# Two graph attention layers with adjacency bias, layer norm and residuals

A Trainium2 kernel in raw Bass, and a series of changes to it. Each change is traced through the code, then its result is given.

The kernel runs 64 graphs of 128 nodes through two attention layers, keeping layer 0's result in the DRAM tensor `x1`. Each engine has its own program of steps (n, g), and one step works on several graphs at different stages: x is loaded for graph 4n+g+7, projected for 4n+g, scored for 4n+g−6, attended for 4n+g−7 and stored for 4n+g−8. Matmul operands are split into high and low float16 parts, and `stack` lays out four part products so that one matmul per head gives the scores; DVE takes row maxima into `top`, pool subtracts them and ACT exponentiates. Buffers alternate between a few slots, and hand-written semaphores, whose counts `Slot` computes from the graph number, order their reuse.

## The inputs

The reference program's inputs, by name, type and shape:

~~~text
x: float32 [64, 128, 384]
adj: float32 [64, 128, 128]
L0_gnn_Wq: float32 [384, 384]
L0_gnn_bq: float32 [384]
L0_gnn_Wk: float32 [384, 384]
L0_gnn_bk: float32 [384]
L0_gnn_Wv: float32 [384, 384]
L0_gnn_bv: float32 [384]
L0_gnn_beta: float32 []
L1_gnn_Wq: float32 [384, 384]
L1_gnn_Wk: float32 [384, 384]
L1_gnn_Wv: float32 [384, 384]
L1_gnn_bv: float32 [384]
L1_gnn_Wo: float32 [384, 384]
L1_gnn_bo: float32 [384]
~~~

## The kernel

This version passes the check below.

~~~python
from contextlib import ExitStack
import numpy as np
import concourse.bass as bass
from concourse import mybir
ALU = mybir.AluOpType
ACT = mybir.ActivationFunctionType
AX_X = mybir.AxisListType.X
F32 = mybir.dt.float32
F16 = mybir.dt.float16
P = 128
HEADS = 12
HD = 32
D = HEADS * HD
KT = D // P
GRAPHS = 64
BG = 4
BLOCKS = GRAPHS // BG
TOK = BG * P
UNIT = 4
UNITS = HEADS // UNIT
FIRST, LAST = range(0, UNITS - 1), range(UNITS - 1, UNITS)
ROWS = P // HD
VW = HD + 1
EPS = 1e-5
WSCALE = 16.0
PSCALE = 1024.0
MASKED = -(2.0**55)
LOWEST = -3.0e38
SCALES = [HD**-0.5 / WSCALE**2, D**-0.5 / WSCALE**2]
BOTH = 2 * BLOCKS
ATTEND = BG + 2
W_Q, W_K, W_V, W_O = range(4)
DMA = 16
class Slot:
    def __init__(self, i, c):
        self.i, self.c = i, c
    def nth(self, k, per=1, offset=0):
        return self.i * (2 * BG * per) + (per * (BG * self.c + k) + offset)
    def block(self, ahead, per=1, offset=0):
        return self.i * (2 * per) + (per * (self.c + ahead) + offset)
    def loaded(self, ahead):
        return (self.i + (self.c + ahead) // 2 + 1) * DMA
    def parity(self, ahead):
        return (self.c + ahead) % 2
def some(value):
    return not isinstance(value, int) or value > 0
def two_layers(nc, x, adj, weights, q_bias, k_bias, v_bias, beta, v1_bias, o_bias, out):
    x1 = nc.dram_tensor("x1", (GRAPHS, P, D), F32, kind="Internal").ap()
    rows_in = [x, x1]
    rows_out = [x1, out]
    with ExitStack() as ctx:
        def sb(name, shape, dt=F32):
            return ctx.enter_context(nc.sbuf_tensor(name, shape, dt))
        def sem(name):
            return ctx.enter_context(nc.semaphore(name))
        def bank(name):
            return ctx.enter_context(nc.psum_tensor(name, [P, 512], F32))
        ident = sb("ident", [P, P])
        w16 = sb("w16", [P, len(weights), 2, KT, D], F16)
        qk_bias = sb("qk_bias", [P, 2, KT])
        v_row = sb("v_row", [P, D])
        res_row = sb("res_row", [P, 2, D])
        beta_col = sb("beta_col", [P, 1])
        half_neg = sb("half_neg", [P, 1])
        xin = sb("xin", [P, 2, BG, D])
        xres = sb("xres", [P, 2, BG, D])
        stats = sb("stats", [P, 2, 6])
        mean_var = sb("mean_var", [P, 2, 2])
        var_eps = sb("var_eps", [P, 2])
        rstd = sb("rstd", [P, 2])
        neg_mean = sb("neg_mean", [P, 2])
        h_rows = sb("h_rows", [P, 2, D])
        hT = sb("hT", [P, 2, 2, KT, TOK], F16)
        qk16 = sb("qk16", [P, 2, 2, KT, TOK], F16)
        stack = sb("stack", [P, 2, 2, HEADS, TOK], F16)
        vals = sb("vals", [P, 2, BG, 2, HEADS, VW], F16)
        vals32 = sb("vals32", [P, 2, D])
        adj_in = sb("adj_in", [P, 2, BG, P])
        bias = sb("bias", [P, 2, BG, P])
        scores = sb("scores", [P, 2, HEADS, P])
        top = sb("top", [P, 2, HEADS])
        probsT = sb("probsT", [P, 2, 2, HEADS, P], F16)
        recip = sb("recip", [P, HEADS])
        zero_top = sb("zero_top", [P, HEADS])
        attn = sb("attn", [P, 2, D])
        attnT = sb("attnT", [P, 2, KT, P], F16)
        y = sb("y", [P, 2, D])
        ps_s = [bank("ps_s0"), bank("ps_s1")]
        ps_t = [bank("ps_t0"), bank("ps_t1")]
        ps_qk = bank("ps_qk")
        ps_v = bank("ps_v")
        ps_o = bank("ps_o")
        ps_turn = bank("ps_turn")
        s_w = [sem(f"s_w{n}") for n in range(3)]
        s_w_hi = sem("s_w_hi")
        s_w_lo = sem("s_w_lo")
        s_small = sem("s_small")
        s_consts = sem("s_consts")
        s_ones = sem("s_ones")
        s_qk_bias = sem("s_qk_bias")
        s_x = [sem(f"s_x{n}") for n in range(2 * BG)]
        s_stats = sem("s_stats")
        s_mean = sem("s_mean")
        s_ln = sem("s_ln")
        s_rstd = sem("s_rstd")
        s_h = sem("s_h")
        s_hT = sem("s_hT")
        s_hT_hi = sem("s_hT_hi")
        s_hT_lo = sem("s_hT_lo")
        s_xres = sem("s_xres")
        s_qk = sem("s_qk")
        s_qk_hi = sem("s_qk_hi")
        s_qk_lo = sem("s_qk_lo")
        s_stack = [[sem(f"s_stack{w}{n}") for n in range(2)] for w in range(2)]
        s_v = sem("s_v")
        s_vals = sem("s_vals")
        s_v_hi = sem("s_v_hi")
        s_v_lo = sem("s_v_lo")
        s_adj = [sem("s_adj0"), sem("s_adj1")]
        s_bias_part = sem("s_bias_part")
        s_bias = sem("s_bias")
        s_s = sem("s_s")
        s_top = sem("s_top")
        s_t = sem("s_t")
        s_probs_hi = sem("s_probs_hi")
        s_probs_lo = sem("s_probs_lo")
        s_shift = sem("s_shift")
        s_exp = sem("s_exp")
        s_o = sem("s_o")
        s_recip = sem("s_recip")
        s_sum = sem("s_sum")
        s_y = sem("s_y")
        s_guard = sem("s_guard")
        s_keep = sem("s_keep")
        s_attn = sem("s_attn")
        s_aT = sem("s_aT")
        s_aT_hi = sem("s_aT_hi")
        s_aT_lo = sem("s_aT_lo")
        s_last = sem("s_last")
        s_out = sem("s_out")
        s_store = [sem("s_store0"), sem("s_store1")]
        def weight(layer, which, part, kt):
            return w16[:, 3 * layer + which, part, kt, :]
        w_stages = [rows.rearrange("p a b -> p (a b)")[:, 0:KT * D]
                    for rows in (scores[:, 0, :, :], scores[:, 1, :, :], xres[:, 1, :, :])]
        w_at = [0, 1, 2, 0, 1, 0, 1]
        w_before = [0, 0, 0, 1, 2, 4, 5]
        def layer_of(n, k):
            return (BG * n + k) // GRAPHS if 0 <= BG * n + k < 2 * GRAPHS else None
        def weights_of_step(n, g):
            if n == -1:
                return range(g, g + 1) if g < 3 else range(0)
            return range(3 + g, 4 + g) if n == 0 else range(0)
        def program(eng, step):
            def slot(s, n):
                for g in range(BG):
                    step(s, n, g)
            slot(Slot(-1, 1), -1)
            for n in range(4):
                slot(Slot(n // 2, n % 2), n)
            with eng.Fori(2, BLOCKS // 2 - 1) as i:
                for c in range(2):
                    slot(Slot(i, c), 4 + c)
            for n in range(BLOCKS - 2, BLOCKS + 4):
                slot(Slot(n // 2, n % 2), n)
            with eng.Fori(BLOCKS // 2 + 2, BLOCKS - 1) as i:
                for c in range(2):
                    slot(Slot(i, c), BLOCKS + 4 + c)
            for n in range(BOTH - 2, BOTH + 2):
                slot(Slot(n // 2, n % 2), n)
        half = TOK // 2
        whole, former, latter = slice(0, TOK), slice(0, half), slice(half, TOK)
        pieces = [((0, whole), (1, former)), ((2, whole), (1, latter)),
                  ((3, whole), (4, former)), ((5, whole), (4, latter))]
        stacked = 4 * ROWS * DMA
        block = ctx.enter_context(nc.Block())
        @block.sync
        def _(sp):
            def value(v):
                return v if isinstance(v, int) else sp.snap(v)
            def load_x(s, n, k):
                q, r = divmod(k, BG)
                layer = layer_of(n, k)
                at = value(s.nth(k, 1, -GRAPHS * layer))
                freed = value(s.nth(k - 2 * BG + 1))
                if layer == 1:
                    stored = value(s.nth(k - r % 2 - GRAPHS, DMA // 2, DMA))
                if some(freed):
                    sp.wait_ge(s_xres, freed)
                    sp.nop(nofuse=True)
                    sp.wait_ge(s_h, freed)
                    sp.nop(nofuse=True)
                if layer == 1:
                    sp.wait_ge(s_store[r % 2], stored)
                    sp.nop(nofuse=True)
                sp.dma_start(xin[:, s.parity(q), r, :], rows_in[layer][at]).then_inc(s_x[BG * s.parity(q) + r], DMA)
            def load_adj(s, n, ahead):
                at = value(s.block(ahead, BG, -GRAPHS * layer_of(n + ahead, 0)))
                freed = value(s.nth(BG * (ahead - 1)))
                if some(freed):
                    sp.wait_ge(s_bias, freed)
                    sp.nop(nofuse=True)
                sp.dma_start(adj_in[:, s.parity(ahead), :, :],
                             adj[bass.ds(at, BG)].rearrange("g n m -> n g m")) \
                    .then_inc(s_adj[s.parity(ahead)], DMA)
            def stack_heads(s, which, ahead):
                split = value(s.nth(BG * ahead + BG // 2 * (which + 1), 2))
                freed = value(s.block(ahead - 1, UNITS * BG))
                sp.wait_ge(s_qk_lo, split)
                sp.nop(nofuse=True)
                if some(freed):
                    sp.wait_ge(s_s, freed)
                    sp.nop(nofuse=True)
                for r in range(4):
                    part = r // 2 if which == 0 else r % 2
                    for j in range(ROWS):
                        sp.dma_start(
                            stack[HD * r:HD * (r + 1), s.parity(ahead), which].rearrange(
                                "d (m j) t -> d m j t", j=ROWS)[:, :, j, :],
                            qk16[HD * j:HD * (j + 1), which, part, :, :]) \
                            .then_inc(s_stack[which][s.parity(ahead)], DMA)
            def load_weight(n):
                if w_before[n] > 0:
                    sp.wait_ge(s_w_lo, w_before[n])
                sp.dma_start(w_stages[w_at[n]].rearrange("p (t n) -> p t n", t=KT),
                             weights[n].rearrange("(t p) n -> p t n", p=P)).then_inc(s_w[w_at[n]], DMA)
            start = Slot(0, 0)
            load_x(start, 0, 0)
            load_weight(0)
            for k in range(1, BG):
                load_x(start, 0, k)
            load_weight(1)
            load_weight(2)
            sp.dma_start(beta_col[:, :], beta.unsqueeze(0).to_broadcast([P, 1])).then_inc(s_small, DMA)
            with nc.allow_non_contiguous_dma(reason="384 biases, once"):
                for n, b in enumerate((q_bias, k_bias)):
                    sp.dma_start(qk_bias[:, n, :], b.rearrange("(m p) -> p m", p=P)).then_inc(s_small, DMA)
            for dst, src in ((v_row[:, :], v1_bias), (res_row[:, 0, :], v_bias), (res_row[:, 1, :], o_bias)):
                sp.dma_start(dst, src.unsqueeze(0).to_broadcast([P, D])).then_inc(s_small, DMA)
            load_adj(start, 0, 0)
            for k in range(BG, 2 * BG):
                load_x(start, 0, k)
            load_adj(start, 0, 1)
            load_weight(3)
            load_weight(4)
            def step(s, n, g):
                if n < 0:
                    return
                if n == 0 and g in (1, 2):
                    load_weight(4 + g)
                if g == 0 and 0 < n <= BOTH:
                    stack_heads(s, 1, -1)
                if g == 2 and n < BOTH:
                    stack_heads(s, 0, 0)
                k = g - 1 + 2 * BG
                if layer_of(n, k) is not None and BG * n + k >= 2 * BG:
                    load_x(s, n, k)
                if g == 0 and 1 <= n < BOTH - 1:
                    load_adj(s, n, 1)
                k = g - ATTEND - 2
                if layer_of(n, k) is not None:
                    layer = layer_of(n, k)
                    at = value(s.nth(k, 1, -GRAPHS * layer))
                    summed = value(s.nth(k + 1))
                    sp.wait_ge(s_sum, summed)
                    sp.nop(nofuse=True)
                    sp.dma_start(rows_out[layer][at], y[:, k % 2, :]).then_inc(s_store[k % 2], DMA)
            program(sp, step)
            for n in range(2):
                sp.wait_ge(s_store[n], DMA * GRAPHS)
                sp.nop(nofuse=True)
        @block.gpsimd
        def _(pool):
            nc.gpsimd.memset(ident[:, :], 1.0).then_inc(s_consts, 1)
            nc.gpsimd.memset(half_neg[:, :], -0.5).then_inc(s_consts, 1)
            pool.wait_ge(s_consts, 2)
            nc.gpsimd.affine_select(out=ident[:, :], in_=ident[:, :], compare_op=ALU.is_equal, fill=0.0,
                                    base=0, pattern=[[1, P]], channel_multiplier=-1).then_inc(s_consts, 1)
            def normaliser(s, k):
                b = k % 2
                pool.wait_ge(s_mean, s.nth(k + 1))
                if some(s.nth(k - 1)):
                    pool.wait_ge(s_h, s.nth(k - 1))
                pool.nop(nofuse=True)
                nc.gpsimd.tensor_scalar(var_eps[:, b:b + 1], mean_var[:, b, 1:2], EPS, 1.0, ALU.add, ALU.mult) \
                    .then_inc(s_ln, 1)
                pool.wait_ge(s_ln, s.nth(k, 2, 1))
                nc.gpsimd.tensor_tensor(rstd[:, b:b + 1], var_eps[:, b:b + 1], half_neg[:, :], ALU.pow) \
                    .then_inc(s_ln, 1)
                pool.wait_ge(s_ln, s.nth(k, 2, 2))
                pool.nop(nofuse=True)
                nc.gpsimd.tensor_scalar(neg_mean[:, b:b + 1], mean_var[:, b, 0:1], rstd[:, b:b + 1], -1.0,
                                        ALU.mult, ALU.mult).then_inc(s_rstd, 1)
            def make_bias(s, layer, g):
                b = s.parity(0)
                if g == 0:
                    pool.wait_ge(s_adj[b], s.loaded(0))
                if some(s.nth(g + 1 - 2 * BG)):
                    pool.wait_ge(s_top, s.nth(g + 1 - 2 * BG, UNITS))
                pool.nop(nofuse=True)
                a, o = adj_in[:, b, g], bias[:, b, g]
                if layer == 0:
                    nc.gpsimd.tensor_scalar(o, a, 0.0, MASKED, ALU.is_le, ALU.mult).then_inc(s_bias_part, 1)
                    nc.gpsimd.tensor_scalar(a, a, beta_col[:, 0:1], 0.0, ALU.mult, ALU.add).then_inc(s_bias_part, 1)
                    pool.wait_ge(s_bias_part, s.nth(g + 1, 2))
                    nc.gpsimd.tensor_tensor(o, o, a, ALU.add).then_inc(s_bias, 1)
                else:
                    nc.gpsimd.tensor_scalar(o, a, 2.0 / SCALES[1], 0.0, ALU.mult, ALU.add).then_inc(s_bias, 1)
            def residual(s, n, k):
                q, r = divmod(k, BG)
                pool.wait_ge(s_x[BG * s.parity(q) + r], s.loaded(q))
                if some(s.nth(k - 2 * BG + 1)):
                    pool.wait_ge(s_sum, s.nth(k - 2 * BG + 1))
                nc.gpsimd.tensor_tensor(xres[:, s.parity(q), r, :], xin[:, s.parity(q), r, :],
                                        res_row[:, layer_of(n, k), :], ALU.add).then_inc(s_xres, 1)
            normaliser(Slot(0, 0), 0)
            pool.wait_ge(s_small, 6 * DMA)
            nc.gpsimd.tensor_scalar(beta_col[:, :], beta_col[:, :], 1.0 / SCALES[0], 0.0, ALU.mult, ALU.add) \
                .then_inc(s_consts, 1)
            pool.wait_ge(s_consts, 4)
            def shift(s, k, units):
                pool.wait_ge(s_top, s.nth(k, UNITS, units.stop))
                heads = slice(UNIT * units.start, UNIT * units.stop)
                t = scores[:, k % 2, heads]
                nc.gpsimd.tensor_tensor(
                    t, t, top[:, k % 2, heads].unsqueeze(2).to_broadcast([P, heads.stop - heads.start, P]),
                    ALU.subtract).then_inc(s_shift, 1)
            def add_residual(s, n, k):
                q, r = divmod(k, BG)
                if layer_of(n, k) == 0:
                    pool.wait_ge(s_y, s.nth(k + 1))
                else:
                    pool.wait_ge(s_out, s.nth(k - GRAPHS + 1))
                nc.gpsimd.tensor_tensor(y[:, k % 2, :], y[:, k % 2, :], xres[:, s.parity(q), r, :], ALU.add) \
                    .then_inc(s_sum, 1)
            def step(s, n, g):
                if layer_of(n, g - ATTEND - 2) == 0:
                    add_residual(s, n, g - ATTEND - 2)
                attends = layer_of(n, g - ATTEND) is not None
                if attends:
                    shift(s, g - ATTEND, FIRST)
                if layer_of(n, g + BG + 1) is not None:
                    normaliser(s, g + BG + 1)
                if attends:
                    shift(s, g - ATTEND, LAST)
                if n == 1 and g == 1:
                    pool.wait_ge(s_w_lo, 3)
                if layer_of(n, g - 1) is not None:
                    residual(s, n, g - 1)
                if 0 <= n < BOTH:
                    make_bias(s, layer_of(n, 0), g)
                if layer_of(n, g - ATTEND - 2) == 1:
                    add_residual(s, n, g - ATTEND - 2)
                if 0 <= n < BOTH:
                    if layer_of(n, 0) == 1:
                        pool.wait_ge(s_v_hi, s.nth(g + 1))
                        nc.gpsimd.tensor_tensor(vals[:, s.parity(0), g, 1, :, 0:HD],
                                                vals32[:, g % 2, :].rearrange("p (h d) -> p h d", h=HEADS),
                                                vals[:, s.parity(0), g, 0, :, 0:HD], ALU.subtract) \
                            .then_inc(s_v_lo, 1)
            program(pool, step)
        @block.scalar
        def _(act):
            def weight_high(n):
                act.wait_ge(s_w[w_at[n]], DMA * w_at[:n + 1].count(w_at[n]))
                nc.scalar.activation(w16[:, n, 0, :, :].rearrange("p t n -> p (t n)"), w_stages[w_at[n]], ACT.Copy,
                                     scale=WSCALE).then_inc(s_w_hi, 1)
            def probs_high(s, k, u):
                act.wait_ge(s_t, s.nth(k, UNITS, u + 1))
                if u == 0 and some(s.nth(k - 1)):
                    act.wait_ge(s_o, s.nth(k - 1))
                nc.scalar.activation(
                    probsT[:, k % 2, 0, UNIT * u:UNIT * (u + 1), :].rearrange("p h k -> p (h k)"),
                    ps_t[(UNITS * k + u) % 2][:, :], ACT.Copy, scale=PSCALE).then_inc(s_probs_hi, 1)
            def exponentials(s, k, units):
                part = 1 if units is FIRST else 2
                act.wait_ge(s_shift, s.nth(k, 2, part))
                t = scores[:, k % 2, UNIT * units.start:UNIT * units.stop]
                nc.scalar.activation(t, t, ACT.Exp).then_inc(s_exp, 1)
            def qk_high(s, n, g, j):
                tile, tokens = pieces[g][j]
                which, m = divmod(tile, KT)
                act.wait_ge(s_qk, s.nth(g, 2, j + 1))
                if m == 0 and some(s.block(0)):
                    act.wait_ge(s_stack[which][s.parity(-1)], s.loaded(-1) * (stacked // DMA))
                dst, src = qk16[:, which, 0, m, tokens], ps_qk[:, tokens]
                if layer_of(n, 0) == 0:
                    nc.scalar.activation(dst, src, ACT.Identity, bias=qk_bias[:, which, m:m + 1]) \
                        .then_inc(s_qk_hi, 1)
                else:
                    nc.scalar.activation(dst, src, ACT.Copy).then_inc(s_qk_hi, 1)
            act.wait_ge(s_qk_bias, 2)
            def step(s, n, g):
                projects = 0 <= n < BOTH
                now, lagged, late = (layer_of(n, g - ATTEND - lag) for lag in range(3))
                k = g + BG
                if layer_of(n, k) is not None:
                    q, r = divmod(k, BG)
                    act.wait_ge(s_rstd, s.nth(k + 1))
                    if some(s.nth(k - 1)):
                        act.wait_ge(s_hT, s.nth(k - 1))
                    b = k % 2
                    nc.scalar.activation(h_rows[:, b, :], xin[:, s.parity(q), r, :], ACT.Identity,
                                         bias=neg_mean[:, b:b + 1], scale=rstd[:, b:b + 1]).then_inc(s_h, 1)
                if lagged is not None:
                    for u in FIRST:
                        probs_high(s, g - ATTEND - 1, u)
                if projects:
                    qk_high(s, n, g, 0)
                k = g - ATTEND - 2
                if late == 1:
                    act.wait_ge(s_aT, s.nth(k, 1, 1 - GRAPHS))
                    nc.scalar.activation(attnT[:, 0, :, :],
                                         ps_turn[:, 0:D].rearrange("p (t k) -> p t k", t=KT), ACT.Copy) \
                        .then_inc(s_aT_hi, 1)
                if lagged is not None:
                    for u in LAST:
                        probs_high(s, g - ATTEND - 1, u)
                if now is not None:
                    exponentials(s, g - ATTEND, FIRST)
                if projects:
                    layer = layer_of(n, 0)
                    act.wait_ge(s_vals if layer else s_v, s.nth(g + 1))
                    if layer_of(n, g - 2 * BG) is not None:
                        act.wait_ge(s_o, s.nth(g - 2 * BG + 1))
                    src = vals32[:, g % 2, :] if layer else ps_v[:, 0:D]
                    nc.scalar.activation(vals[:, s.parity(0), g, 0, :, 0:HD],
                                         src.rearrange("p (h d) -> p h d", h=HEADS), ACT.Copy).then_inc(s_v_hi, 1)
                k = g - ATTEND - 2
                if late == 1:
                    act.wait_ge(s_last, s.nth(k - GRAPHS + 1))
                    act.wait_ge(s_store[k % 2], s.nth(k - k % 2, DMA // 2))
                    nc.scalar.activation(y[:, k % 2, :], ps_o[:, 0:D], ACT.Copy, scale=1.0 / WSCALE).then_inc(s_out, 1)
                k = g + BG
                if layer_of(n, k) is not None:
                    q, r = divmod(k, BG)
                    act.wait_ge(s_hT, s.nth(k + 1))
                    if g == 0 and n >= 1:
                        act.wait_ge(s_v, s.nth(0))
                    nc.scalar.activation(hT[:, s.parity(q), 0, :, P * r:P * (r + 1)],
                                         ps_turn[:, 0:D].rearrange("p (t k) -> p t k", t=KT), ACT.Relu) \
                        .then_inc(s_hT_hi, 1)
                if projects:
                    qk_high(s, n, g, 1)
                if now is not None:
                    exponentials(s, g - ATTEND, LAST)
                for m in weights_of_step(n, g):
                    weight_high(m)
            program(act, step)
        @block.vector
        def _(dve):
            def weight_low(n):
                dve.wait_ge(s_w_hi, n + 1)
                nc.vector.scalar_tensor_tensor(w16[:, n, 1, :, :].rearrange("p t n -> p (t n)"), w_stages[w_at[n]],
                                               WSCALE, w16[:, n, 0, :, :].rearrange("p t n -> p (t n)"),
                                               ALU.mult, ALU.subtract).then_inc(s_w_lo, 1)
            def statistics(s, k):
                q, r = divmod(k, BG)
                b = k % 2
                dve.wait_ge(s_x[BG * s.parity(q) + r], s.loaded(q))
                if some(s.nth(k - 1)):
                    dve.wait_ge(s_rstd, s.nth(k - 1))
                nc.vector.bn_stats(stats[:, b, :], xin[:, s.parity(q), r, :]).then_inc(s_stats, 1)
            def aggregate(s, k):
                b = k % 2
                dve.wait_ge(s_stats, s.nth(k + 1))
                dve.nop(nofuse=True)
                nc.vector.bn_aggr(mean_var[:, b, :], stats[:, b, :]).then_inc(s_mean, 1)
            def scores_and_tops(s, n, k, units):
                q, r = divmod(k, BG)
                if units is FIRST:
                    dve.wait_ge(s_bias, s.nth(k + 1))
                    if some(s.nth(k - 1)):
                        dve.wait_ge(s_t, s.nth(k - 1, UNITS))
                for u in units:
                    dve.wait_ge(s_s, s.nth(k, UNITS, u + 1))
                    dve.nop(nofuse=True)
                    for j in range(UNIT):
                        h = UNIT * u + j
                        ins = nc.vector.tensor_tensor_reduce(
                            scores[:, k % 2, h, :], ps_s[(UNITS * k + u) % 2][:, P * j:P * (j + 1)],
                            bias[:, s.parity(q), r, :], SCALES[layer_of(n, k)], LOWEST, ALU.add, ALU.max,
                            top[:, k % 2, h:h + 1])
                    ins.then_inc(s_top, 1)
            def probs_low(s, k, u):
                dve.wait_ge(s_probs_hi, s.nth(k, UNITS, u + 1))
                lo, hi = (probsT[:, k % 2, part, UNIT * u:UNIT * (u + 1), :].rearrange("p h k -> p (h k)")
                          for part in (1, 0))
                nc.vector.scalar_tensor_tensor(lo, ps_t[(UNITS * k + u) % 2][:, :], PSCALE, hi,
                                               ALU.mult, ALU.subtract).then_inc(s_probs_lo, 1)
            def qk_low(s, n, g, j):
                tile, tokens = pieces[g][j]
                which, m = divmod(tile, KT)
                dve.wait_ge(s_qk_hi, s.nth(g, 2, j + 1))
                dst, hi, src = qk16[:, which, 1, m, tokens], qk16[:, which, 0, m, tokens], ps_qk[:, tokens]
                if layer_of(n, 0) == 0:
                    nc.vector.scalar_tensor_tensor(dst, src, qk_bias[:, which, m:m + 1], hi,
                                                   ALU.add, ALU.subtract).then_inc(s_qk_lo, 1)
                else:
                    nc.vector.tensor_tensor(dst, src, hi, ALU.subtract).then_inc(s_qk_lo, 1)
            def values(s, n, g):
                def heads(rows):
                    return rows.rearrange("p (h d) -> p h d", h=HEADS)
                if layer_of(n, 0) == 0:
                    dve.wait_ge(s_v_hi, s.nth(g + 1))
                    nc.vector.tensor_tensor(vals[:, s.parity(0), g, 1, :, 0:HD], heads(ps_v[:, 0:D]),
                                            vals[:, s.parity(0), g, 0, :, 0:HD], ALU.subtract).then_inc(s_vals, 1)
                else:
                    dve.wait_ge(s_v, s.nth(g + 1))
                    if layer_of(n, g - 2) == 1:
                        dve.wait_ge(s_v_lo, s.nth(g - 1, 1, -GRAPHS))
                    nc.vector.tensor_tensor(vals32[:, g % 2, :], ps_v[:, 0:D], v_row[:, :], ALU.add).then_inc(s_vals, 1)
            def normalise(s, n, k):
                layer = layer_of(n, k)
                dve.wait_ge(s_o, s.nth(k + 1))
                o = ps_o[:, 0:HEADS * VW].rearrange("p (h d) -> p h d", h=HEADS)
                sums = o[:, :, HD]
                nc.vector.reciprocal(recip[:, :], sums).then_inc(s_recip, 1)
                if layer == 1:
                    nc.vector.scalar_tensor_tensor(zero_top[:, :], top[:, k % 2, :], 0.0, sums,
                                                   ALU.is_equal, ALU.mult).then_inc(s_guard, 1)
                    dve.wait_ge(s_recip, s.nth(k + 1))
                    dve.wait_ge(s_guard, s.nth(k - GRAPHS + 1))
                    nc.vector.scalar_tensor_tensor(recip[:, :], zero_top[:, :], WSCALE * PSCALE * P, recip[:, :],
                                                   ALU.not_equal, ALU.mult).then_inc(s_keep, 1)
                    dve.wait_ge(s_keep, s.nth(k - GRAPHS + 1))
                    if layer_of(n, k - 2) == 1:
                        dve.wait_ge(s_aT, s.nth(k - GRAPHS - 1))
                    dst, ready = attn[:, k % 2, :], s_attn
                else:
                    dve.wait_ge(s_recip, s.nth(k + 1))
                    if layer_of(n, k - 2) == 0:
                        dve.wait_ge(s_store[k % 2], s.nth(k - k % 2, DMA // 2))
                    dst, ready = y[:, k % 2, :], s_y
                nc.vector.tensor_tensor(dst.rearrange("p (h d) -> p h d", h=HEADS), o[:, :, 0:HD],
                                        recip[:, :].unsqueeze(2).to_broadcast([P, HEADS, HD]), ALU.mult) \
                    .then_inc(ready, 1)
            for part, one in enumerate((WSCALE, 0.0)):
                for n in range(2):
                    nc.vector.memset(vals[:, n, :, part, :, HD:VW], one).then_inc(s_ones, 1)
            statistics(Slot(0, 0), 0)
            aggregate(Slot(0, 0), 0)
            dve.wait_ge(s_small, 6 * DMA)
            for b in (qk_bias[:, :, :], v_row[:, :]):
                nc.vector.tensor_scalar(b, b, WSCALE, None, ALU.mult).then_inc(s_qk_bias, 1)
            dve.wait_ge(s_qk_bias, 2)
            dve.wait_ge(s_ones, 4)
            def step(s, n, g):
                projects = 0 <= n < BOTH
                now, lagged, late = (layer_of(n, g - ATTEND - lag) for lag in range(3))
                if now is not None:
                    scores_and_tops(s, n, g - ATTEND, FIRST)
                if lagged is not None:
                    for u in FIRST:
                        probs_low(s, g - ATTEND - 1, u)
                if layer_of(n, g + BG + 1) is not None:
                    statistics(s, g + BG + 1)
                if projects:
                    qk_low(s, n, g, 0)
                if layer_of(n, g + BG + 1) is not None:
                    aggregate(s, g + BG + 1)
                k = g - ATTEND - 2
                if late == 1:
                    dve.wait_ge(s_aT_hi, s.nth(k - GRAPHS + 1))
                    nc.vector.tensor_tensor(attnT[:, 1, :, :],
                                            ps_turn[:, 0:D].rearrange("p (t k) -> p t k", t=KT),
                                            attnT[:, 0, :, :], ALU.subtract).then_inc(s_aT_lo, 1)
                if now is not None:
                    scores_and_tops(s, n, g - ATTEND, LAST)
                if projects and layer_of(n, 0) == 1:
                    values(s, n, g)
                if lagged is not None:
                    for u in LAST:
                        probs_low(s, g - ATTEND - 1, u)
                if projects and layer_of(n, 0) == 0:
                    values(s, n, g)
                k = g + BG
                if layer_of(n, k) is not None:
                    q, r = divmod(k, BG)
                    dve.wait_ge(s_hT_hi, s.nth(k + 1))
                    nc.vector.scalar_tensor_tensor(hT[:, s.parity(q), 1, :, P * r:P * (r + 1)],
                                                   ps_turn[:, 0:D].rearrange("p (t k) -> p t k", t=KT), 0.0,
                                                   hT[:, s.parity(q), 0, :, P * r:P * (r + 1)],
                                                   ALU.max, ALU.subtract).then_inc(s_hT_lo, 1)
                if projects:
                    qk_low(s, n, g, 1)
                if lagged is not None:
                    normalise(s, n, g - ATTEND - 1)
                for m in weights_of_step(n, g):
                    weight_low(m)
            program(dve, step)
        @block.tensor
        def _(pe):
            pe.wait_ge(s_consts, 3)
            def turn(rows):
                for t in range(KT):
                    ins = nc.tensor.transpose(ps_turn[:, P * t:P * (t + 1)], rows[:, P * t:P * (t + 1)], ident[:, :])
                return ins
            def split_product(dst, stationary, moving):
                for t in range(KT):
                    for n, (a, b) in enumerate(((0, 0), (0, 1), (1, 0))):
                        ins = nc.tensor.matmul(dst, stationary(a, t), moving(b, t),
                                               start=(t == 0 and n == 0), stop=(t == KT - 1 and n == 2))
                return ins
            def score_unit(s, k, u):
                q, r = divmod(k, BG)
                if u == 0 and r == 0:
                    for which in range(2):
                        pe.wait_ge(s_stack[which][s.parity(q)], s.loaded(q) * (stacked // DMA))
                if some(s.nth(k, UNITS, u - 1)):
                    pe.wait_ge(s_top, s.nth(k, UNITS, u - 1))
                for j in range(UNIT):
                    h = UNIT * u + j
                    ins = nc.tensor.matmul(ps_s[(UNITS * k + u) % 2][:, P * j:P * (j + 1)],
                                           stack[:, s.parity(q), 0, h, P * r:P * (r + 1)],
                                           stack[:, s.parity(q), 1, h, P * r:P * (r + 1)],
                                           start=True, stop=True)
                ins.then_inc(s_s, 1)
            def turn_unit(s, k, u):
                if u == FIRST.start:
                    pe.wait_ge(s_exp, s.nth(k, 2, 1))
                if u == LAST.start:
                    pe.wait_ge(s_exp, s.nth(k, 2, 2))
                if some(s.nth(k, UNITS, u - 1)):
                    pe.wait_ge(s_probs_lo, s.nth(k, UNITS, u - 1))
                for j in range(UNIT):
                    ins = nc.tensor.transpose(ps_t[(UNITS * k + u) % 2][:, P * j:P * (j + 1)],
                                              scores[:, k % 2, UNIT * u + j, :], ident[:, :])
                ins.then_inc(s_t, 1)
            def attend(s, n, k):
                q, r = divmod(k, BG)
                pe.wait_ge(s_probs_lo, s.nth(k, UNITS, UNITS))
                if layer_of(n, k) == 1:
                    pe.wait_ge(s_v_lo, s.nth(k - GRAPHS + 1))
                if layer_of(n, k - 1) == 0:
                    pe.wait_ge(s_y, s.nth(k))
                elif layer_of(n, k - 1) == 1:
                    pe.wait_ge(s_out, s.nth(k - GRAPHS))
                for h in range(HEADS):
                    for m, (a, b) in enumerate(((0, 0), (0, 1), (1, 0))):
                        ins = nc.tensor.matmul(ps_o[:, VW * h:VW * (h + 1)], probsT[:, k % 2, a, h, :],
                                               vals[:, s.parity(q), r, b, h, :], start=(m == 0), stop=(m == 2))
                ins.then_inc(s_o, 1)
            def project(s, n, g, j):
                tile, tokens = pieces[g][j]
                which, m = divmod(tile, KT)
                if g == 0 and j == 0:
                    pe.wait_ge(s_hT_lo, s.nth(BG))
                if some(s.nth(g, 2, j)):
                    pe.wait_ge(s_qk_lo, s.nth(g, 2, j))
                b = s.parity(0)
                split_product(ps_qk[:, tokens],
                              lambda a, kt: weight(layer_of(n, 0), which, a, kt)[:, P * m:P * (m + 1)],
                              lambda a, kt: hT[:, b, a, kt, tokens]).then_inc(s_qk, 1)
            def project_values(s, n, g):
                if some(s.nth(g)):
                    pe.wait_ge(s_vals, s.nth(g))
                b = s.parity(0)
                split_product(ps_v[:, 0:D], lambda a, kt: hT[:, b, a, kt, P * g:P * (g + 1)],
                              lambda a, kt: weight(layer_of(n, 0), W_V, a, kt)).then_inc(s_v, 1)
            def step(s, n, g):
                projects = 0 <= n < BOTH
                k = g - ATTEND
                now, lagged, late = (layer_of(n, k - lag) for lag in range(3))
                if n == 0 and g == 0:
                    pe.wait_ge(s_w_lo, 3)
                if n == BLOCKS and g == 0:
                    pe.wait_ge(s_w_lo, len(weights))
                if now is not None:
                    for u in FIRST:
                        score_unit(s, k, u)
                if lagged is not None:
                    for u in FIRST:
                        turn_unit(s, k - 1, u)
                if projects:
                    project(s, n, g, 0)
                if late == 1:
                    pe.wait_ge(s_attn, s.nth(k - 1 - GRAPHS))
                    if layer_of(n, g + BG - 1) is not None:
                        pe.wait_ge(s_hT_lo, s.nth(g + BG))
                    elif layer_of(n, k - 3) == 1:
                        pe.wait_ge(s_aT_lo, s.nth(k - 2 - GRAPHS))
                    turn(attn[:, k % 2, :]).then_inc(s_aT, 1)
                if now is not None:
                    for u in LAST:
                        score_unit(s, k, u)
                if lagged is not None:
                    for u in LAST:
                        turn_unit(s, k - 1, u)
                if projects:
                    project_values(s, n, g)
                if late == 1:
                    pe.wait_ge(s_aT_lo, s.nth(k - 1 - GRAPHS))
                    split_product(ps_o[:, 0:D], lambda a, kt: attnT[:, a, kt, :],
                                  lambda a, kt: weight(1, W_O, a, kt)).then_inc(s_last, 1)
                if layer_of(n, g + BG) is not None:
                    pe.wait_ge(s_h, s.nth(g + BG + 1))
                    if some(s.nth(g + BG)):
                        pe.wait_ge(s_hT_lo, s.nth(g + BG))
                    if late == 1:
                        pe.wait_ge(s_aT_lo, s.nth(k - 1 - GRAPHS))
                    turn(h_rows[:, g % 2, :]).then_inc(s_hT, 1)
                if projects:
                    project(s, n, g, 1)
                if lagged is not None:
                    attend(s, n, k - 1)
            program(pe, step)
_WEIGHTS = ['L0_gnn_Wq', 'L0_gnn_Wk', 'L0_gnn_Wv', 'L1_gnn_Wq', 'L1_gnn_Wk', 'L1_gnn_Wv', 'L1_gnn_Wo']
_INS = ['x', 'adj', 'L0_gnn_bq', 'L0_gnn_bk', 'L0_gnn_bv', 'L0_gnn_beta', 'L1_gnn_bv', 'L1_gnn_bo']
def kernel(**inputs):
    import concourse.bacc as _bacc
    from concourse.bass_utils import run_bass_kernel_spmd as _run
    nc = _bacc.Bacc("TRN2", target_bir_lowering=False, num_devices=1)
    arrays, args = {}, {}
    for name in _INS + _WEIGHTS:
        a = np.asarray(inputs[name])
        if name.startswith('L1_gnn_W'):
            a = a.T
        a = np.ascontiguousarray(a.reshape((1,)) if a.ndim == 0 else a)
        arrays[f"in_{name}_dram"] = a
        args[name] = nc.dram_tensor(f"in_{name}_dram", a.shape, mybir.dt.from_np(a.dtype), kind="ExternalInput").ap()
    out = nc.dram_tensor("out_0_dram", (GRAPHS, P, D), F32, kind="ExternalOutput").ap()
    two_layers(nc, args['x'], args['adj'], [args[n] for n in _WEIGHTS], args['L0_gnn_bq'], args['L0_gnn_bk'],
               args['L0_gnn_bv'], args['L0_gnn_beta'], args['L1_gnn_bv'], args['L1_gnn_bo'], out)
    r = _run(nc, [arrays], core_ids=[0])
    return r.results[0]["out_0_dram"]
~~~

## The check

Each version is built for the chip and then run in the instruction-level simulator with its race detector on. The run must end, and the outputs must be finite and agree with the reference within bounds. A version can fail by a data race (a PSUM bank conflict among them), a semaphore race, a deadlock, NaN or inf, wrong values, a read of memory that it has not written, or a refusal by the build. The simulator fills memory that was never written with NaN and refuses most reads of bytes that still belong to an earlier tile.

## Change 1, to the kernel above

~~~diff
--- before.py
+++ after.py
@@ -78,13 +78,13 @@
         adj_in = sb("adj_in", [P, 2, BG, P])
         bias = sb("bias", [P, 2, BG, P])
         scores = sb("scores", [P, 2, HEADS, P])
-        top = sb("top", [P, 2, HEADS])
+        top = sb("top", [P, 4, HEADS])
         probsT = sb("probsT", [P, 2, 2, HEADS, P], F16)
         recip = sb("recip", [P, HEADS])
         zero_top = sb("zero_top", [P, HEADS])
         attn = sb("attn", [P, 2, D])
         attnT = sb("attnT", [P, 2, KT, P], F16)
-        y = sb("y", [P, 2, D])
+        y = sb("y", [P, 4, D])
         ps_s = [bank("ps_s0"), bank("ps_s1")]
         ps_t = [bank("ps_t0"), bank("ps_t1")]
         ps_qk = bank("ps_qk")
@@ -138,7 +138,7 @@
         s_aT_lo = sem("s_aT_lo")
         s_last = sem("s_last")
         s_out = sem("s_out")
-        s_store = [sem("s_store0"), sem("s_store1")]
+        s_store = [sem(f"s_store{n}") for n in range(4)]
         def weight(layer, which, part, kt):
             return w16[:, 3 * layer + which, part, kt, :]
         w_stages = [rows.rearrange("p a b -> p (a b)")[:, 0:KT * D]
@@ -184,14 +184,14 @@
                 at = value(s.nth(k, 1, -GRAPHS * layer))
                 freed = value(s.nth(k - 2 * BG + 1))
                 if layer == 1:
-                    stored = value(s.nth(k - r % 2 - GRAPHS, DMA // 2, DMA))
+                    stored = value(s.nth(k - r - GRAPHS, DMA // 4, DMA))
                 if some(freed):
                     sp.wait_ge(s_xres, freed)
                     sp.nop(nofuse=True)
                     sp.wait_ge(s_h, freed)
                     sp.nop(nofuse=True)
                 if layer == 1:
-                    sp.wait_ge(s_store[r % 2], stored)
+                    sp.wait_ge(s_store[r], stored)
                     sp.nop(nofuse=True)
                 sp.dma_start(xin[:, s.parity(q), r, :], rows_in[layer][at]).then_inc(s_x[BG * s.parity(q) + r], DMA)
             def load_adj(s, n, ahead):
@@ -264,10 +264,10 @@
                     summed = value(s.nth(k + 1))
                     sp.wait_ge(s_sum, summed)
                     sp.nop(nofuse=True)
-                    sp.dma_start(rows_out[layer][at], y[:, k % 2, :]).then_inc(s_store[k % 2], DMA)
+                    sp.dma_start(rows_out[layer][at], y[:, k % 4, :]).then_inc(s_store[k % 4], DMA)
             program(sp, step)
-            for n in range(2):
-                sp.wait_ge(s_store[n], DMA * GRAPHS)
+            for n in range(4):
+                sp.wait_ge(s_store[n], DMA * 2 * GRAPHS // 4)
                 sp.nop(nofuse=True)
         @block.gpsimd
         def _(pool):
@@ -323,7 +323,7 @@
                 heads = slice(UNIT * units.start, UNIT * units.stop)
                 t = scores[:, k % 2, heads]
                 nc.gpsimd.tensor_tensor(
-                    t, t, top[:, k % 2, heads].unsqueeze(2).to_broadcast([P, heads.stop - heads.start, P]),
+                    t, t, top[:, k % 4, heads].unsqueeze(2).to_broadcast([P, heads.stop - heads.start, P]),
                     ALU.subtract).then_inc(s_shift, 1)
             def add_residual(s, n, k):
                 q, r = divmod(k, BG)
@@ -331,14 +331,14 @@
                     pool.wait_ge(s_y, s.nth(k + 1))
                 else:
                     pool.wait_ge(s_out, s.nth(k - GRAPHS + 1))
-                nc.gpsimd.tensor_tensor(y[:, k % 2, :], y[:, k % 2, :], xres[:, s.parity(q), r, :], ALU.add) \
+                nc.gpsimd.tensor_tensor(y[:, k % 4, :], y[:, k % 4, :], xres[:, s.parity(q), r, :], ALU.add) \
                     .then_inc(s_sum, 1)
             def step(s, n, g):
-                if layer_of(n, g - ATTEND - 2) == 0:
-                    add_residual(s, n, g - ATTEND - 2)
                 attends = layer_of(n, g - ATTEND) is not None
                 if attends:
                     shift(s, g - ATTEND, FIRST)
+                if layer_of(n, g - ATTEND - 2) == 0:
+                    add_residual(s, n, g - ATTEND - 2)
                 if layer_of(n, g + BG + 1) is not None:
                     normaliser(s, g + BG + 1)
                 if attends:
@@ -429,8 +429,8 @@
                 k = g - ATTEND - 2
                 if late == 1:
                     act.wait_ge(s_last, s.nth(k - GRAPHS + 1))
-                    act.wait_ge(s_store[k % 2], s.nth(k - k % 2, DMA // 2))
-                    nc.scalar.activation(y[:, k % 2, :], ps_o[:, 0:D], ACT.Copy, scale=1.0 / WSCALE).then_inc(s_out, 1)
+                    act.wait_ge(s_store[k % 4], s.nth(k - k % 4, DMA // 4))
+                    nc.scalar.activation(y[:, k % 4, :], ps_o[:, 0:D], ACT.Copy, scale=1.0 / WSCALE).then_inc(s_out, 1)
                 k = g + BG
                 if layer_of(n, k) is not None:
                     q, r = divmod(k, BG)
@@ -480,7 +480,7 @@
                         ins = nc.vector.tensor_tensor_reduce(
                             scores[:, k % 2, h, :], ps_s[(UNITS * k + u) % 2][:, P * j:P * (j + 1)],
                             bias[:, s.parity(q), r, :], SCALES[layer_of(n, k)], LOWEST, ALU.add, ALU.max,
-                            top[:, k % 2, h:h + 1])
+                            top[:, k % 4, h:h + 1])
                     ins.then_inc(s_top, 1)
             def probs_low(s, k, u):
                 dve.wait_ge(s_probs_hi, s.nth(k, UNITS, u + 1))
@@ -517,7 +517,7 @@
                 sums = o[:, :, HD]
                 nc.vector.reciprocal(recip[:, :], sums).then_inc(s_recip, 1)
                 if layer == 1:
-                    nc.vector.scalar_tensor_tensor(zero_top[:, :], top[:, k % 2, :], 0.0, sums,
+                    nc.vector.scalar_tensor_tensor(zero_top[:, :], top[:, k % 4, :], 0.0, sums,
                                                    ALU.is_equal, ALU.mult).then_inc(s_guard, 1)
                     dve.wait_ge(s_recip, s.nth(k + 1))
                     dve.wait_ge(s_guard, s.nth(k - GRAPHS + 1))
@@ -529,9 +529,9 @@
                     dst, ready = attn[:, k % 2, :], s_attn
                 else:
                     dve.wait_ge(s_recip, s.nth(k + 1))
-                    if layer_of(n, k - 2) == 0:
-                        dve.wait_ge(s_store[k % 2], s.nth(k - k % 2, DMA // 2))
-                    dst, ready = y[:, k % 2, :], s_y
+                    if layer_of(n, k - 4) == 0:
+                        dve.wait_ge(s_store[k % 4], s.nth(k - k % 4, DMA // 4))
+                    dst, ready = y[:, k % 4, :], s_y
                 nc.vector.tensor_tensor(dst.rearrange("p (h d) -> p h d", h=HEADS), o[:, :, 0:HD],
                                         recip[:, :].unsqueeze(2).to_broadcast([P, HEADS, HD]), ALU.mult) \
                     .then_inc(ready, 1)
~~~

The change deepens `top` and `y` to four slots with four `s_store` semaphores, and puts the first `shift` ahead of layer 0's `add_residual`. Two things are to be checked: whether each `s_store[k % 4]` wait proves that graph k-4's store has finished before `y[:, k % 4, :]` is rewritten, and whether the new order on `pool` leaves no circle of waits through `s_top`, `s_y` and `s_sum`.

Graph G's store adds 16 to `s_store[G % 4]`, where G//4 stores precede it. `normalise` and ACT's output copy wait for `s.nth(k - k % 4, DMA // 4)` = 16·(G//4), all of those, the last being graph G−4's. Store G needs the row not yet written, so no other increment can fill the count. `load_x` waits for 16·(j//4) + 16 on `s_store[r]`, exactly store j, and each semaphore ends at 32 stores, the awaited 512.

At step t = 4n+g, pool's `shift` awaits the first tops of graph t−6, then `add_residual` awaits `s_y` for graph t−8. DVE normalises t−8 at the end of step t−1, needing store t−12, and starts step t with the tops of t−6, needing PE's first units of step t plus `s_bias` and `s_t` from earlier steps. Neither needs this `add_residual`. `s_sum` is awaited only by SP's store of t−8 and by `residual`, which needs t−9. Every wait points back, so there is no circle.

Verdict: it passes the check.

Result: the version passed the check.

## Change 2, on top of change 1

~~~diff
--- before.py
+++ after.py
@@ -480,7 +480,7 @@
                         ins = nc.vector.tensor_tensor_reduce(
                             scores[:, k % 2, h, :], ps_s[(UNITS * k + u) % 2][:, P * j:P * (j + 1)],
                             bias[:, s.parity(q), r, :], SCALES[layer_of(n, k)], LOWEST, ALU.add, ALU.max,
-                            top[:, k % 4, h:h + 1])
+                            top[:, k % 2, h:h + 1])
                     ins.then_inc(s_top, 1)
             def probs_low(s, k, u):
                 dve.wait_ge(s_probs_hi, s.nth(k, UNITS, u + 1))
@@ -550,6 +550,8 @@
                 now, lagged, late = (layer_of(n, g - ATTEND - lag) for lag in range(3))
                 if now is not None:
                     scores_and_tops(s, n, g - ATTEND, FIRST)
+                if late is not None:
+                    normalise(s, n, g - ATTEND - 2)
                 if lagged is not None:
                     for u in FIRST:
                         probs_low(s, g - ATTEND - 1, u)
@@ -584,8 +586,6 @@
                                                    ALU.max, ALU.subtract).then_inc(s_hT_lo, 1)
                 if projects:
                     qk_low(s, n, g, 1)
-                if lagged is not None:
-                    normalise(s, n, g - ATTEND - 1)
                 for m in weights_of_step(n, g):
                     weight_low(m)
             program(dve, step)
~~~

The change makes `scores_and_tops` write `top` at `k % 2` and moves `normalise` one step later, behind the first score units. Two things are to be checked: whether `attend` and the layer 1 output path still get `s_y` and `s_attn` without a circle of waits, and whether `shift` and `normalise` read the `top` slot that `scores_and_tops` wrote for the same graph.

PE's `attend` comes last in step t = 4n+g, handles graph t−7, and awaits `s_y` for graph t−8, or `s_out` in layer 1. DVE now runs `normalise` for t−8 in step t, behind `scores_and_tops` for t−6, whose first two units PE issues at the start of that step. `normalise` awaits `s_o` from `attend` in step t−1. In layer 1 the `s_attn` wait before `turn(attn[:, k % 2, :])` also stands after those units. No circle forms here.

`scores_and_tops` writes `top[:, k % 2, h:h + 1]`, so only slots 0 and 1 of the four are ever written. `shift` still reads `top[:, k % 4, heads]`. Graphs 0 and 1 agree. For graph 2, at step 8, DVE puts the maxima in slot 0 and raises `s_top`; pool's wait for 3·2 + 2 = 8 passes and the subtraction reads slot 2, which no instruction has written. The semaphore count is right and the slot is wrong. `normalise` has the same mismatch, but it reads `top` only in layer 1, long afterwards.

Verdict: it reads memory that it has not written, or goes out of bounds.

Result: the version read memory that it had not written, or went out of bounds.

~~~text
RuntimeError: Attempt to read data for sbuf tensor top (id: 29) accessed memory that's uninitialized
~~~

## Change 3, on top of change 1

~~~diff
--- before.py
+++ after.py
@@ -147,6 +147,10 @@
         w_before = [0, 0, 0, 1, 2, 4, 5]
         def layer_of(n, k):
             return (BG * n + k) // GRAPHS if 0 <= BG * n + k < 2 * GRAPHS else None
+        def two_qk_banks(n, g):
+            return n == 0 or n == 1 and g < ATTEND + 1 - BG
+        def qk_bank(n, g, j):
+            return ps_o if j == 1 and two_qk_banks(n, g) else ps_qk
         def weights_of_step(n, g):
             if n == -1:
                 return range(g, g + 1) if g < 3 else range(0)
@@ -314,10 +318,11 @@
                 nc.gpsimd.tensor_tensor(xres[:, s.parity(q), r, :], xin[:, s.parity(q), r, :],
                                         res_row[:, layer_of(n, k), :], ALU.add).then_inc(s_xres, 1)
             normaliser(Slot(0, 0), 0)
-            pool.wait_ge(s_small, 6 * DMA)
-            nc.gpsimd.tensor_scalar(beta_col[:, :], beta_col[:, :], 1.0 / SCALES[0], 0.0, ALU.mult, ALU.add) \
-                .then_inc(s_consts, 1)
-            pool.wait_ge(s_consts, 4)
+            def scale_beta():
+                pool.wait_ge(s_small, 6 * DMA)
+                nc.gpsimd.tensor_scalar(beta_col[:, :], beta_col[:, :], 1.0 / SCALES[0], 0.0, ALU.mult, ALU.add) \
+                    .then_inc(s_consts, 1)
+                pool.wait_ge(s_consts, 4)
             def shift(s, k, units):
                 pool.wait_ge(s_top, s.nth(k, UNITS, units.stop))
                 heads = slice(UNIT * units.start, UNIT * units.stop)
@@ -334,6 +339,8 @@
                 nc.gpsimd.tensor_tensor(y[:, k % 4, :], y[:, k % 4, :], xres[:, s.parity(q), r, :], ALU.add) \
                     .then_inc(s_sum, 1)
             def step(s, n, g):
+                if n == 0 and g == 0:
+                    scale_beta()
                 attends = layer_of(n, g - ATTEND) is not None
                 if attends:
                     shift(s, g - ATTEND, FIRST)
@@ -383,14 +390,15 @@
                 act.wait_ge(s_qk, s.nth(g, 2, j + 1))
                 if m == 0 and some(s.block(0)):
                     act.wait_ge(s_stack[which][s.parity(-1)], s.loaded(-1) * (stacked // DMA))
-                dst, src = qk16[:, which, 0, m, tokens], ps_qk[:, tokens]
+                dst, src = qk16[:, which, 0, m, tokens], qk_bank(n, g, j)[:, tokens]
                 if layer_of(n, 0) == 0:
                     nc.scalar.activation(dst, src, ACT.Identity, bias=qk_bias[:, which, m:m + 1]) \
                         .then_inc(s_qk_hi, 1)
                 else:
                     nc.scalar.activation(dst, src, ACT.Copy).then_inc(s_qk_hi, 1)
-            act.wait_ge(s_qk_bias, 2)
             def step(s, n, g):
+                if n == 0 and g == 0:
+                    act.wait_ge(s_qk_bias, 2)
                 projects = 0 <= n < BOTH
                 now, lagged, late = (layer_of(n, g - ATTEND - lag) for lag in range(3))
                 k = g + BG
@@ -402,6 +410,8 @@
                     b = k % 2
                     nc.scalar.activation(h_rows[:, b, :], xin[:, s.parity(q), r, :], ACT.Identity,
                                          bias=neg_mean[:, b:b + 1], scale=rstd[:, b:b + 1]).then_inc(s_h, 1)
+                for m in weights_of_step(n, g):
+                    weight_high(m)
                 if lagged is not None:
                     for u in FIRST:
                         probs_high(s, g - ATTEND - 1, u)
@@ -444,8 +454,6 @@
                     qk_high(s, n, g, 1)
                 if now is not None:
                     exponentials(s, g - ATTEND, LAST)
-                for m in weights_of_step(n, g):
-                    weight_high(m)
             program(act, step)
         @block.vector
         def _(dve):
@@ -492,7 +500,7 @@
                 tile, tokens = pieces[g][j]
                 which, m = divmod(tile, KT)
                 dve.wait_ge(s_qk_hi, s.nth(g, 2, j + 1))
-                dst, hi, src = qk16[:, which, 1, m, tokens], qk16[:, which, 0, m, tokens], ps_qk[:, tokens]
+                dst, hi, src = qk16[:, which, 1, m, tokens], qk16[:, which, 0, m, tokens], qk_bank(n, g, j)[:, tokens]
                 if layer_of(n, 0) == 0:
                     nc.vector.scalar_tensor_tensor(dst, src, qk_bias[:, which, m:m + 1], hi,
                                                    ALU.add, ALU.subtract).then_inc(s_qk_lo, 1)
@@ -540,16 +548,19 @@
                     nc.vector.memset(vals[:, n, :, part, :, HD:VW], one).then_inc(s_ones, 1)
             statistics(Slot(0, 0), 0)
             aggregate(Slot(0, 0), 0)
-            dve.wait_ge(s_small, 6 * DMA)
-            for b in (qk_bias[:, :, :], v_row[:, :]):
-                nc.vector.tensor_scalar(b, b, WSCALE, None, ALU.mult).then_inc(s_qk_bias, 1)
-            dve.wait_ge(s_qk_bias, 2)
-            dve.wait_ge(s_ones, 4)
+            def scale_biases():
+                dve.wait_ge(s_small, 6 * DMA)
+                for b in (qk_bias[:, :, :], v_row[:, :]):
+                    nc.vector.tensor_scalar(b, b, WSCALE, None, ALU.mult).then_inc(s_qk_bias, 1)
+                dve.wait_ge(s_qk_bias, 2)
+                dve.wait_ge(s_ones, 4)
             def step(s, n, g):
+                if n == 0 and g == 0:
+                    scale_biases()
                 projects = 0 <= n < BOTH
                 now, lagged, late = (layer_of(n, g - ATTEND - lag) for lag in range(3))
-                if now is not None:
-                    scores_and_tops(s, n, g - ATTEND, FIRST)
+                if late is not None:
+                    normalise(s, n, g - ATTEND - 2)
                 if lagged is not None:
                     for u in FIRST:
                         probs_low(s, g - ATTEND - 1, u)
@@ -574,6 +585,8 @@
                         probs_low(s, g - ATTEND - 1, u)
                 if projects and layer_of(n, 0) == 0:
                     values(s, n, g)
+                for m in weights_of_step(n, g):
+                    weight_low(m)
                 k = g + BG
                 if layer_of(n, k) is not None:
                     q, r = divmod(k, BG)
@@ -584,10 +597,8 @@
                                                    ALU.max, ALU.subtract).then_inc(s_hT_lo, 1)
                 if projects:
                     qk_low(s, n, g, 1)
-                if lagged is not None:
-                    normalise(s, n, g - ATTEND - 1)
-                for m in weights_of_step(n, g):
-                    weight_low(m)
+                if layer_of(n, g - ATTEND + 1) is not None:
+                    scores_and_tops(s, n, g - ATTEND + 1, FIRST)
             program(dve, step)
         @block.tensor
         def _(pe):
~~~

The change adds `qk_bank` to alternate early projections between `ps_qk` and `ps_o`, defers the start-up scaling, and reorders weight splitting, `normalise` and the first `scores_and_tops`. Two things are to be checked: whether `project` writes the bank that `qk_high` and `qk_low` read for each piece, and whether the tensor engine can issue the units that the earlier `scores_and_tops` awaits without needing later vector work.

`project` is untouched and passes `ps_qk[:, tokens]` to `split_product` for every piece, while `qk_high` and `qk_low` now read `qk_bank(n, g, j)[:, tokens]`. For n = 0 and j = 1 that helper returns `ps_o`. The writers of `ps_o` are `attend`, first for graph 0 at n = 1, g = 3, and layer 1's output product. At n = 0, g = 0, PE puts the second piece, tile 1 over `former`, into columns 0 to 255 of `ps_qk` and brings `s_qk` to 2. ACT's `act.wait_ge(s_qk, s.nth(g, 2, j + 1))` passes, and the activation reads columns 0 to 255 of `ps_o`, seven steps before anything writes that bank. The wait orders the right product against the wrong bank.

DVE awaits the units of graph t−5 at the end of step t, and PE issues them first in step t+1. Until then PE needs `s_qk_lo`, `s_probs_lo`, `s_y` and `s_top` values that DVE produces earlier in step t, so that place holds; it is first reached at step 5, after the bad read.

Verdict: it reads memory that it has not written, or goes out of bounds.

Result: the version read memory that it had not written, or went out of bounds.

~~~text
RuntimeError: Attempt to read data for psum tensor ps_o (id: 7) accessed memory that's uninitialized
~~~

## Change 4, on top of change 1

~~~diff
--- before.py
+++ after.py
@@ -548,8 +548,8 @@
             def step(s, n, g):
                 projects = 0 <= n < BOTH
                 now, lagged, late = (layer_of(n, g - ATTEND - lag) for lag in range(3))
-                if now is not None:
-                    scores_and_tops(s, n, g - ATTEND, FIRST)
+                if late is not None:
+                    normalise(s, n, g - ATTEND - 2)
                 if lagged is not None:
                     for u in FIRST:
                         probs_low(s, g - ATTEND - 1, u)
@@ -584,8 +584,8 @@
                                                    ALU.max, ALU.subtract).then_inc(s_hT_lo, 1)
                 if projects:
                     qk_low(s, n, g, 1)
-                if lagged is not None:
-                    normalise(s, n, g - ATTEND - 1)
+                if layer_of(n, g - ATTEND + 1) is not None:
+                    scores_and_tops(s, n, g - ATTEND + 1, FIRST)
                 for m in weights_of_step(n, g):
                     weight_low(m)
             program(dve, step)
@@ -666,9 +666,6 @@
                     pe.wait_ge(s_w_lo, 3)
                 if n == BLOCKS and g == 0:
                     pe.wait_ge(s_w_lo, len(weights))
-                if now is not None:
-                    for u in FIRST:
-                        score_unit(s, k, u)
                 if lagged is not None:
                     for u in FIRST:
                         turn_unit(s, k - 1, u)
@@ -702,6 +699,9 @@
                     turn(h_rows[:, g % 2, :]).then_inc(s_hT, 1)
                 if projects:
                     project(s, n, g, 1)
+                if layer_of(n, k + 1) is not None:
+                    for u in FIRST:
+                        score_unit(s, k + 1, u)
                 if lagged is not None:
                     attend(s, n, k - 1)
             program(pe, step)
~~~

The change issues each graph's first score units and their `scores_and_tops` at the end of the preceding step, and moves `normalise` to the next step's start. Two things are to be checked: whether `stack` is loaded and the `scores` and `top` slots are free at the earlier point, and whether `normalise` has finished with `ps_o` before `attend` or the output product overwrites it.

At the end of step t = 4n+g PE scores two units of graph t−5. A block's first graph, 4q, falls at step 4q+5; `score_unit` awaits 16 copies of 16 per block on each `s_stack`, and SP issues the second batch at step 4q+4, needing `s_qk_lo` values from step 4q+3. The slot `scores[:, k % 2]` held graph t−7: DVE awaits `s_t` at 3·(t−6), whose turns PE issues earlier in step t. The `top` slot held graph t−9, which layer 1's `normalise` read in step t−1 and `shift` read before those turns. Unit 1 needs all tops of t−6, done midway through DVE's step. The earlier point is safe.

`normalise` for t−8 opens DVE's step t, needing `s_o` from PE's step t−1. `attend` for t−7 closes PE's step t and awaits `s_y` from the last operation that reads `ps_o`. In layer 1, `turn` awaits `s_attn`, the output product awaits `s_aT_lo` after that turn, and `attend` awaits `s_out`. Each overwrite follows its read.

Verdict: it passes the check.

Result: the version passed the check.

## Change 5, on top of change 1

~~~diff
--- before.py
+++ after.py
@@ -138,7 +138,7 @@
         s_aT_lo = sem("s_aT_lo")
         s_last = sem("s_last")
         s_out = sem("s_out")
-        s_store = [sem(f"s_store{n}") for n in range(4)]
+        s_store = [sem("s_store0"), sem("s_store1")]
         def weight(layer, which, part, kt):
             return w16[:, 3 * layer + which, part, kt, :]
         w_stages = [rows.rearrange("p a b -> p (a b)")[:, 0:KT * D]
@@ -184,14 +184,14 @@
                 at = value(s.nth(k, 1, -GRAPHS * layer))
                 freed = value(s.nth(k - 2 * BG + 1))
                 if layer == 1:
-                    stored = value(s.nth(k - r - GRAPHS, DMA // 4, DMA))
+                    stored = value(s.nth(k - r % 2 - GRAPHS, DMA // 2, DMA))
                 if some(freed):
                     sp.wait_ge(s_xres, freed)
                     sp.nop(nofuse=True)
                     sp.wait_ge(s_h, freed)
                     sp.nop(nofuse=True)
                 if layer == 1:
-                    sp.wait_ge(s_store[r], stored)
+                    sp.wait_ge(s_store[r % 2], stored)
                     sp.nop(nofuse=True)
                 sp.dma_start(xin[:, s.parity(q), r, :], rows_in[layer][at]).then_inc(s_x[BG * s.parity(q) + r], DMA)
             def load_adj(s, n, ahead):
@@ -264,10 +264,10 @@
                     summed = value(s.nth(k + 1))
                     sp.wait_ge(s_sum, summed)
                     sp.nop(nofuse=True)
-                    sp.dma_start(rows_out[layer][at], y[:, k % 4, :]).then_inc(s_store[k % 4], DMA)
+                    sp.dma_start(rows_out[layer][at], y[:, k % 4, :]).then_inc(s_store[k % 2], DMA)
             program(sp, step)
-            for n in range(4):
-                sp.wait_ge(s_store[n], DMA * 2 * GRAPHS // 4)
+            for n in range(2):
+                sp.wait_ge(s_store[n], DMA * GRAPHS)
                 sp.nop(nofuse=True)
         @block.gpsimd
         def _(pool):
@@ -429,7 +429,7 @@
                 k = g - ATTEND - 2
                 if late == 1:
                     act.wait_ge(s_last, s.nth(k - GRAPHS + 1))
-                    act.wait_ge(s_store[k % 4], s.nth(k - k % 4, DMA // 4))
+                    act.wait_ge(s_store[k % 2], s.nth(k - k % 2 - 2, DMA // 2))
                     nc.scalar.activation(y[:, k % 4, :], ps_o[:, 0:D], ACT.Copy, scale=1.0 / WSCALE).then_inc(s_out, 1)
                 k = g + BG
                 if layer_of(n, k) is not None:
@@ -530,7 +530,7 @@
                 else:
                     dve.wait_ge(s_recip, s.nth(k + 1))
                     if layer_of(n, k - 4) == 0:
-                        dve.wait_ge(s_store[k % 4], s.nth(k - k % 4, DMA // 4))
+                        dve.wait_ge(s_store[k % 2], s.nth(k - k % 2 - 2, DMA // 2))
                     dst, ready = y[:, k % 4, :], s_y
                 nc.vector.tensor_tensor(dst.rearrange("p (h d) -> p h d", h=HEADS), o[:, :, 0:HD],
                                         recip[:, :].unsqueeze(2).to_broadcast([P, HEADS, HD]), ALU.mult) \
@@ -550,6 +550,8 @@
                 now, lagged, late = (layer_of(n, g - ATTEND - lag) for lag in range(3))
                 if now is not None:
                     scores_and_tops(s, n, g - ATTEND, FIRST)
+                if late is not None:
+                    normalise(s, n, g - ATTEND - 2)
                 if lagged is not None:
                     for u in FIRST:
                         probs_low(s, g - ATTEND - 1, u)
@@ -584,8 +586,6 @@
                                                    ALU.max, ALU.subtract).then_inc(s_hT_lo, 1)
                 if projects:
                     qk_low(s, n, g, 1)
-                if lagged is not None:
-                    normalise(s, n, g - ATTEND - 1)
                 for m in weights_of_step(n, g):
                     weight_low(m)
             program(dve, step)
~~~

The change returns to two `s_store` semaphores while keeping four `y` slots, lowers the store waits by one store, and moves `normalise` one step later. Two things are to be checked: whether `normalise` still reads `ps_o` and `top` before they are overwritten, and whether each `s_store[k % 2]` value can be reached only once the particular store being waited for has completed.

In DVE's step t = 4n+g, `scores_and_tops` for graph t−6 precedes `normalise` for t−8; their `top` slots differ by two of four. `attend` for t−7 awaits `s_y` or `s_out`, and the output product awaits `s_aT_lo`, which follows `s_attn`. Both reads are safe.

Stores G−4 and G−2 raise the same `s_store[G % 2]`, and the wait asks for G//2 − 1 stores, the count through G−4. Store G−2 does not await store G−4; its own row awaited only G−6. Earlier graphs are backed by a load or stack batch issued after store G−4 and already awaited, but the loads end at step 120. For graph 120, at ACT's step 128, stores 116 and 118 were issued at steps 124 and 126, and the only batch between them is first awaited at step 130.

The Trainium skill's page "DMA: Bandwidth & Descriptors" says engines finish independently and each posts its increment after its own earlier writes, so a whole later batch on the same queue that uses every engine of an earlier store proves that store, but early increments of a later store can fill an earlier one's count. Store 118 can complete the 59-store count while 116 still reads `y[:, 0, :]`, which ACT then overwrites.

Verdict: it fails with a semaphore race.

Result: the version failed with a semaphore race.

~~~text
SemaphoreRace: Activation (I-5312) waits for semaphore $160 s_store0 >= 944, which can be met by SP (I-1523) (incremented it to 944) and also by SP (I-1549) (incremented it to 960): on hardware the wait may pass after either.
~~~

## Change 6, on top of change 1

~~~diff
--- before.py
+++ after.py
@@ -323,7 +323,7 @@
                 heads = slice(UNIT * units.start, UNIT * units.stop)
                 t = scores[:, k % 2, heads]
                 nc.gpsimd.tensor_tensor(
-                    t, t, top[:, k % 4, heads].unsqueeze(2).to_broadcast([P, heads.stop - heads.start, P]),
+                    t, t, top[:, k % 2, heads].unsqueeze(2).to_broadcast([P, heads.stop - heads.start, P]),
                     ALU.subtract).then_inc(s_shift, 1)
             def add_residual(s, n, k):
                 q, r = divmod(k, BG)
@@ -331,9 +331,11 @@
                     pool.wait_ge(s_y, s.nth(k + 1))
                 else:
                     pool.wait_ge(s_out, s.nth(k - GRAPHS + 1))
-                nc.gpsimd.tensor_tensor(y[:, k % 4, :], y[:, k % 4, :], xres[:, s.parity(q), r, :], ALU.add) \
+                nc.gpsimd.tensor_tensor(y[:, k % 2, :], y[:, k % 2, :], xres[:, s.parity(q), r, :], ALU.add) \
                     .then_inc(s_sum, 1)
             def step(s, n, g):
+                if layer_of(n, g - ATTEND - 2) == 0:
+                    add_residual(s, n, g - ATTEND - 2)
                 attends = layer_of(n, g - ATTEND) is not None
                 if attends:
                     shift(s, g - ATTEND, FIRST)
@@ -550,6 +552,8 @@
                 now, lagged, late = (layer_of(n, g - ATTEND - lag) for lag in range(3))
                 if now is not None:
                     scores_and_tops(s, n, g - ATTEND, FIRST)
+                if late is not None:
+                    normalise(s, n, g - ATTEND - 2)
                 if lagged is not None:
                     for u in FIRST:
                         probs_low(s, g - ATTEND - 1, u)
@@ -584,8 +588,6 @@
                                                    ALU.max, ALU.subtract).then_inc(s_hT_lo, 1)
                 if projects:
                     qk_low(s, n, g, 1)
-                if lagged is not None:
-                    normalise(s, n, g - ATTEND - 1)
                 for m in weights_of_step(n, g):
                     weight_low(m)
             program(dve, step)
~~~

The change indexes `top` in `shift` and `y` in `add_residual` by `k % 2`, inserts a layer 0 `add_residual` call at the start of the `pool` step, and moves `normalise` one step later. Two things are to be checked: whether `add_residual` runs once per graph so `s_sum` counts finished rows, and whether those indices name the slots that `scores_and_tops`, `normalise` and the stores use.

At n = 2, g = 0, `g - ATTEND - 2` is −8, graph 0, so the inserted lines call `add_residual`; the version it starts from already has that call after `shift(s, g - ATTEND, FIRST)`, and it stays. Both calls wait for `s_y` at 1, which one `normalise` satisfies. The second add reads the `y[:, 0, :]` that the first wrote; pool's only wait between is on `s_top`, none on `s_sum`. The Trainium skill's "GPSIMD Engine Reference" says completion gates only what waits on the semaphore and does not hold back the next Pool instruction. The read is unordered against the write: a data race. Even in order, the residual is added twice, and `s_sum` reaches 2 on graph 0 alone, releasing graph 1's store early.

`scores_and_tops` puts graph 2's maxima in `top` slot 2, and `shift` reads slot 0; `normalise` and the store use `y` slot 2, and `add_residual` changes slot 0. Those slots hold written data, so these faults give wrong values, and graph 2's add, which awaits no store, may also change slot 0 while store 0 reads it; the race on graph 0 comes first.

Verdict: it fails with a data race.

Result: the version failed with a data race.

~~~text
RaceCondition: Single-core race (core 0)
READ(y) without proper synchronization with prior op WRITE(y) which is Pool instruction #84, but this READ is only synchronized with Pool instructions through #82.
Prior Instruction I-1791 :  PL TensorTensor wait:S[s_y]>=1 out=[dt.float32@y_set:[[1536, 128], [1, 384]]] in=[dt.float32@y_set:[[1536, 128], [1, 384]], dt.float32@xres_set:[[3072, 128], [1, 384]]] op=AluOpType.add  update:S[s_sum]++1
Current Instruction I-1795 :  PL TensorTensor wait:S[s_y]>=1 out=[dt.float32@y_set:[[1536, 128], [1, 384]]] in=[dt.float32@y_set:[[1536, 128], [1, 384]], dt.float32@xres_set:[[3072, 128], [1, 384]]] op=AluOpType.add  update:S[s_sum]++1
~~~
